# A change to a kernel

A Trainium2 kernel in raw Bass. Each change is traced through the code before it is run; then its result is given, and at the end why.

## The inputs

The reference program's inputs, by name, type and shape:

~~~text
L0_attn_x: float32 [2, 512, 256]
L0_attn_w_qkv: float32 [768, 256]
L0_attn_w_out: float32 [256, 256]
L0_ffn_Wg: float32 [16, 256]
L0_ffn_W1: float32 [16, 176, 256]
L0_ffn_W3: float32 [16, 176, 256]
L0_ffn_W2: float32 [16, 256, 176]
L0_ffn_Ws1: float32 [352, 256]
L0_ffn_Ws3: float32 [352, 256]
L0_ffn_Ws2: float32 [256, 352]
L0_c: float32 [2, 256]
L0_wmod: float32 [256, 1536]
L1_attn_Wq: float32 [256, 256]
L1_attn_bq: float32 [256]
L1_attn_Wk: float32 [16, 256]
L1_attn_bk: float32 [16]
L1_attn_Wv: float32 [16, 256]
L1_attn_bv: float32 [16]
L1_attn_Wo: float32 [256, 256]
L1_attn_bo: float32 [256]
L1_ffn_w12: float32 [8, 256, 256]
L1_ffn_w3: float32 [8, 256, 128]
L1_ffn_router_w: float32 [8, 256]
L1_ffn_expert_bias: float32 [8]
L1_ffn_sw1: float32 [1024, 256]
L1_ffn_sw2: float32 [1024, 256]
L1_ffn_sw3: float32 [256, 1024]
L1_c: float32 [2, 256]
L1_wmod: float32 [256, 1536]
~~~

## The kernel

This version passes the check below. Parts that the changes do not touch are left out, as marked.

~~~python
from contextlib import ExitStack
import numpy as np
import concourse.bass as bass
from concourse import mybir
F32 = mybir.dt.float32
F32R = mybir.dt.float32r
I32 = mybir.dt.int32
ACT = mybir.ActivationFunctionType
ALU = mybir.AluOpType
X = mybir.AxisListType.X
P = 128
B, S, D = 2, 512, 256
KC = D // P
NT = S // P
H, DH = 16, 16
UNITS = B * H
WIN = 64
KEYS0 = P + WIN
NEG = -2.0 ** 100
EPS = 1e-5
SCALE = DH ** -0.5
VW = 2 * DH
# ... lines 23 to 29 stand in the diff
SLOTS = 4
QUADS = UNITS // SLOTS
BQ = QUADS // B
WIDTH1 = [2 * P, 2 * P, 3 * P, 4 * P]
BANK1 = [(0, 0), (0, 2 * P), (1, 0), (2, 0)]
ORDER1 = [0, 1, 3, 2]
SPAN1 = sum((NT - kb) * P for kb in range(NT))
START1 = {kb: sum((NT - j) * P for j in ORDER1[:i]) for i, kb in enumerate(ORDER1)}
O_BANK = [6, 7]
SPAN0 = NT * KEYS0
# ... lines 40 to 53 left out
def build(nc, io, out):
    ctx = ExitStack()
    with ctx:
# ... lines 57 to 60 left out
        PS = ctx.enter_context(nc.psum_tensor("PS", [P, 8, 512], F32))
        q_scr = [nc.dram_tensor(f"q{l}_scr", [UNITS, ROWSM, S], F32, kind="Internal").ap() for l in range(2)]
        k0_scr = nc.dram_tensor("k0_scr", [UNITS, 2, DH, S], F32, kind="Internal").ap()
        k1_scr = nc.dram_tensor("k1_scr", [B, 2, DH, S], F32, kind="Internal").ap()
        x = sb("x", [P, B, NT, D])
        ident = sb("ident", [P, P])
        identR = sb("identR", [P, P], F32R)
        maskR = sb("maskR", [P, 5 * KEYS0 + 3 * P], F32R)
        mask0 = [maskR[:, 0:2 * KEYS0], maskR[:, KEYS0:3 * KEYS0]]
        mask0T = maskR[:, 3 * KEYS0:5 * KEYS0]
        mask1 = maskR[:, 5 * KEYS0:5 * KEYS0 + 2 * P]
# ... lines 72 to 119 left out
        nmx = sb("nmx", [P, UNITS * NT])
        mxT = [sb(f"mxT_{n}", [H * NT, B, P], F32R) for n in ("hi", "lo")]
# ... lines 122 to 163 left out
        modT_taken = sem("modT_taken")
# ... lines 165 to 175 left out
        qhi = sem("qhi")
        qlo = sem("qlo")
        v_taken = sem("v_taken")
        v1_taken = sem("v1_taken")
# ... lines 180 to 182 left out
        scr1_written = sem("scr1_written")
        k1_loaded = sem("k1_loaded")
# ... lines 185 to 196 left out
        at = []
        for l in range(2):
            at.append({n: sem(f"at{l}_{n}") for n in (
                "qk0", "qk1", "qk2", "qk3", "qm", "s", "mxd", "mt", "mhi", "mlo", "mw0", "mw1", "st", "p", "vs", "o", "oe",
                "rd", "on", "od", "oz", "oh", "ol")})
        ff = []
        for l in range(2):
            ff.append({n: sem(f"ff{l}_{n}") for n in (
                "w0", "w1", "hi_w", "split", "g", "u", "silu", "gu", "hid", "hi", "lo", "w2",
# ... lines 206 to 211 stand in the diff
        def store_maxima(eng, l, b):
            for part, done in ((0, "mhi"), (1, "mlo")):
                eng.wait_ge(at[l][done], b + 1)
                eng.dma_start(q_scr[l][b * H:(b + 1) * H, ROWS + part, :].rearrange("u (t q) -> u t q", q=P),
                              mxT[part][:, b, :].bitcast(F32)).then_inc(at[l][f"mw{b}"], 16)
        @block.sync
        def _(sp):
            def load(name, dst, src):
                sp.dma_start(dst, src).then_inc(loaded[name], 16)
            load("ct", ct[:, :, :, :], io["ct"])
            for b in range(B):
                load(f"x{b}", x[:, b, :, :], io["x"][b * S:(b + 1) * S, :].rearrange("(t p) d -> p t d", p=P))
            w0 = io["wmod0"].rearrange("(k p) n -> p k n", p=P)
            load("wmod0a", wmod[0][:, :, 0:2 * D], w0[:, :, 0:2 * D])
            load("ident", ident[:, :], io["ident"])
# ... lines 227 to 241 left out
            for n, (name, w) in enumerate((("wout0", OC), ("wq1", KC), ("wout1", OC))):
                if n:
                    sp.wait_ge(split, n)
                else:
                    sp.wait_ge(wqkv_ready, 1)
                load(name, w_flat[:, 0:w, :], io[name].rearrange("k p n -> p k n"))
            for b in range(B):
                for i, m in enumerate(ORDER0[b]):
                    u = b * H + 8 * (m % 2)
                    for part, done in ((0, qhi), (1, qlo)):
                        sp.wait_ge(done, 4 * b + i + 1)
                        src = qkR[part][:, m, :].bitcast(F32)
                        if m >= 2:
                            sp.dma_start(k0_scr[u:u + 8, part, :, :], src).then_inc(scr0_written[m], 16)
                        else:
                            for row in (2 * part, 2 * part + 1):
                                sp.dma_start(q_scr[0][u:u + 8, row * DH:(row + 1) * DH, :], src)\
                                    .then_inc(scr0_written[m], 16)
            def load_keys_major(l, u):
                s = u % SLOTS
                if u >= SLOTS:
                    sp.wait_ge(at[l]["st"], u - 3)
                sp.dma_start(qk[s][0:ROWSM, 0:S].bitcast(F32), q_scr[l][u, :, :]).then_inc(at[l][f"qk{s}"], 16)
                if l == 0:
                    rows = k0_scr[u, :, :, :].rearrange("r d t -> (r d) t")
                    for half in range(2):
                        sp.dma_start(qk[s][half * ROWS // 2:(half + 1) * ROWS // 2, S + WIN:].bitcast(F32), rows)\
                            .then_inc(at[l][f"qk{s}"], 16)
            def load_attention(l):
                for b in range(B):
                    sp.wait_ge(at[l][f"mw{b}"], 16 * 2)
                    for u in range(b * H, (b + 1) * H):
                        load_keys_major(l, u)
            store_maxima(sp, 0, 0)
            sp.wait_ge(consts, CONSTS)
            for m in range(4):
                sp.wait_ge(scr0_written[m], 16 * (4, 2)[m // 2] * B)
            load_attention(0)
            def load_ffn(l, p, s, i):
                if not (isinstance(p, int) and p == 0):
                    sp.wait_ge(ff[l]["split"], 2 * p + s - 1)
                sp.dma_start(fw[s][:, :], io[f"ffn{l}"][bass.ds(i, 1), :, :].rearrange("a p n -> (a p) n"))\
                    .then_inc(ff[l][f"w{s}"], 16)
            def load_ffn_all(l):
                for s in range(2):
                    load_ffn(l, 0, s, s)
                with sp.Fori(1, TILES[l] // 2) as p:
# ... lines 289 to 293 left out
            for b in range(B):
                for part, done in ((0, qhi), (1, qlo)):
                    sp.wait_ge(done, 4 * B + 3 * b + 3)
                    for c in range(KC):
                        u = b * H + 8 * c
                        for row in (2 * part, 2 * part + 1):
# ... lines 300 to 307 stand in the diff
            store_maxima(sp, 1, 0)
            sp.wait_ge(at[0]["st"], UNITS)
            load_attention(1)
            load_ffn_all(1)
            for b in range(B):
                for i in range(2):
                    sp.wait_ge(x_new, 2 * B * 3 + 2 * b + i + 1)
                    rows = slice(b * S + i * S // 2, b * S + (i + 1) * S // 2)
                    sp.dma_start(out[rows, :].rearrange("(t p) d -> p t d", p=P), x[:, b, 2 * i:2 * i + 2, :])\
                        .then_inc(out_written, 16)
            sp.wait_ge(out_written, 16 * 2 * B)
        @block.gpsimd
        def _(pool):
# ... lines 321 to 328 left out
            pool.wait_ge(loaded["ident"], 16)
            nc.gpsimd.tensor_copy(identR[:, :], ident[:, :]).then_inc(consts, 1)
            pool.wait_ge(loaded["mask"], 16)
            for to, (start, end) in ((0, (0, 2)), (2, (1, 3)), (4, (2, 5))):
                nc.gpsimd.tensor_copy(maskR[:, to * KEYS0:(to + end - start) * KEYS0],
                                      mask_raw[:, start * KEYS0:end * KEYS0]).then_inc(consts, 1)
# ... lines 335 to 339 left out
            for i, rows in enumerate([k1[ROWS:ROWSM, :, :]] + [t[ROWS:ROWSM, S + WIN:] for t in qk]):
# ... lines 341 to 343 left out
            for name, pair, raw in (("wout0", wout[0], w_flat[:, 0:OC, :]), ("wq1", wq1, w_flat[:, 0:KC, :]),
# ... lines 345 to 347 left out
                nc.gpsimd.tensor_tensor(pair[1][:, :, :], raw, pair[0][:, :, :].bitcast(F32), ALU.subtract)\
                    .then_inc(split, 1)
            def ge(s, value):
                if not (isinstance(value, int) and value <= 0):
                    pool.wait_ge(s, value)
            def take_values(g):
                if g >= 2:
                    pool.wait_ge(at[0]["o"], g - 1)
                for s in range(SLOTS):
                    nc.gpsimd.tensor_tensor(Vs[SLOTS * (g % 2) + s][:, :, 0:DH], V[:, :, SLOTS * g + s, :],
                                            zeroR[:, 0:NT * DH].bitcast(F32).rearrange("p (t d) -> p t d", d=DH), ALU.add)\
                        .then_inc(at[0]["vs"], 1)
            def out_low(l, g):
                pool.wait_ge(at[l]["oh"], g + 1)
                b, c = g // BQ, g % BQ
                nc.gpsimd.tensor_tensor(oT[b][1][:, c, :], oN, oT[b][0][:, c, :].bitcast(F32), ALU.subtract)\
                    .then_inc(at[l]["ol"], 1)
# ... lines 365 to 400 left out
        def _(pe):
            def ge(s, value):
                if not (isinstance(value, int) and value <= 0):
                    pe.wait_ge(s, value)
# ... lines 405 to 412 left out
            def shifts(l, j, bank):
                col = (0, 1, 3, 4)[j // 2] * D + (j % 2) * P
# ... lines 415 to 434 left out
            def gates(l):
                pe.wait_ge(scb_done, l + 1)
                if l == 0:
                    pe.wait_ge(loaded["wmod0b"], 16)
                    pe.wait_ge(v_taken, 2 * B)
                for g in range(2):
                    for b in range(B):
                        col = (2, 5)[g] * D
                        for k in range(KC):
                            ins = nc.tensor.matmul(PS[:, GATE_BANK[l] + g, b * D:(b + 1) * D],
                                                   scb[:, k * B + b, :],
                                                   wmod[l][:, k, col:col + D], start=k == 0, stop=k == KC - 1)
                ins.then_inc(mod_ps, 1)
            def norm_transposes(n):
                for b in range(B):
                    pe.wait_ge(xn_ready[b], n + 1)
                    if n == 0:
                        pe.wait_ge(loaded["ident"], 16)
                    if n == 2 and b == 0:
                        pe.wait_ge(gate_taken, 4)
                    if b == 1 and n < 3:
                        pe.wait_ge((modT_taken, modT_taken, shifts1_taken)[n], (1, 2, 1)[n])
# ... lines 457 to 463 left out
            def project0(b, m):
# ... lines 465 to 471 left out
                bank = BANK0[b][m]
                if m < 4:
                    product(PS[:, bank, :], lambda a, c: wqkv[a][:, c, m * P:(m + 1) * P],
                            lambda a, c: hR[a][:, c, b, :], KC).then_inc(proj, 1)
                    return
                for j in range(2):
                    t = 2 * (m - 4) + j
                    ins = product(PS[:, bank, j * D:(j + 1) * D], lambda a, c: hR[a][:, c, b, t * P:(t + 1) * P],
# ... lines 480 to 482 left out
            def project1(b, m):
# ... lines 484 to 491 left out
                bank = BANKS1[b][m]
                if m < 2:
                    ins = product(PS[:, bank, :], lambda a, c: wq1[a][:, c, m * P:(m + 1) * P],
                                  lambda a, c: hR[a][:, c, b, :], KC)
                elif m == 2:
                    for c in range(KC):
                        ins = nc.tensor.matmul(PS[:, bank, :], wkv1[:, c, 0:P], hF[:, c, b, :],
                                               start=c == 0, stop=c == KC - 1)
                else:
                    for t in range(NT):
                        for c in range(KC):
                            ins = nc.tensor.matmul(PS[:, bank, t * DH:(t + 1) * DH], hF[:, c, b, t * P:(t + 1) * P],
                                                   wkv1[:, c, P:], start=c == 0, stop=c == KC - 1)
                ins.then_inc(proj, 1)
# ... lines 506 to 518 stand in the diff
                                               k[:, t * P - before:(t + 1) * P], start=False, stop=True,
                                               skip_group_check=True)
# ... lines 521 to 530 stand in the diff
                    ins = nc.tensor.matmul(PS[:, bank, col + qt * P:col + WIDTH1[qt]], identR[:, :],
                                           mask1[:, 0:diagonal], start=False, stop=True, skip_group_check=True)
                    if qt:
                        ins.then_inc(a["s"], 1)
# ... lines 535 to 543 stand in the diff
                if l == 0:
# ... lines 545 to 575 stand in the diff
                                               qk[s][:, kb * P:kb * P + KEYS0], start=False, stop=True,
                                               skip_group_check=True)
                    ins.then_inc(a["st"], 1)
# ... lines 579 to 585 stand in the diff
                                           skip_group_check=True)
                ins.then_inc(a["st"], 1)
            def values(l, g):
# ... lines 589 to 594 stand in the diff
                for kb in range(NT):
                    for s in range(SLOTS):
                        slot = SLOTS * (g % 2) + s
                        if l == 0:
                            col, n = kb * KEYS0, min(KEYS0, S - kb * P)
                            v = Vs[slot][:, kb, :]
                        else:
                            col, n = START1[kb], S - kb * P
                            v = V1[:, kb, g // BQ, :]
                        ins = nc.tensor.matmul(PS[s * VW:(s + 1) * VW, O_BANK[g % 2], kb * P:kb * P + n], v,
                                               probs[l][slot][:, col:col + n],
                                               start=kb == 0, stop=kb == NT - 1, skip_group_check=True,
                                               tile_position=(0, s * VW))
                ins.then_inc(a["o"], 1)
            def project_out(l, b, chunks, first, tiles=range(NT)):
                for t in tiles:
                    dst = PS[:, Y_BANK[b] + t // 2, (t % 2) * D:(t % 2 + 1) * D]
                    for c in chunks:
                        for i, (a, w) in enumerate(PASSES):
                            start = first and c == chunks[0] and i == 0
                            ins = nc.tensor.matmul(dst, oT[b][a][:, c, t * P:(t + 1) * P], wout[l][w][:, c, :],
                                                   start=start, stop=c == OC - 1 and i == len(PASSES) - 1,
                                                   skip_group_check=not first)
# ... lines 618 to 639 stand in the diff
                project_out(l, 0, range(OC), True, (0,))
            def next0(*ms):
                return [lambda m=m: project0(1, m) for m in ms]
            for m in range(6):
# ... lines 644 to 646 left out
            def out_projection(l):
                zero(*range(Y_BANK[1], Y_BANK[1] + 2))
                project_out(l, 0, range(OC), True, range(1, NT))
                pe.wait_ge(at[l]["ol"], QUADS - 1)
                project_out(l, 1, range(OC - 1), False)
                pe.wait_ge(at[l]["ol"], QUADS)
# ... lines 653 to 664 left out
            def combine_rows(l):
                pe.wait_ge(cp_ready, l + 1)
                for b in range(B):
                    for t in range(NT):
                        ins = nc.tensor.transpose(PS[0:SELK, 6 + b, t * P:(t + 1) * P], cparts[:, b, t, :], ident[:, :])
# ... lines 670 to 678 left out
            def zero(*banks):
                for bank in banks:
                    nc.tensor.matmul(PS[:, bank, :], zeroR[:, :], maskR[:, 0:S], start=True, stop=True)
            def ffn(l):
# ... lines 683 to 739 left out
                with pe.Fori(2, TILES[l] // 2) as p:
# ... lines 741 to 754 left out
            ffn(0)
            shifts1()
            gates(1)
            norm_transposes(2)
# ... lines 759 to 765 stand in the diff
            zero(0, 1, 2, 3)
            logits(1)
            ffn(1)
        @block.scalar
        def _(act):
            def ge(s, value):
                if not (isinstance(value, int) and value <= 0):
                    act.wait_ge(s, value)
            act.wait_ge(loaded["ct"], 16)
            nc.scalar.activation(sc[:, :, :, :], ct[:, :, :, :], ACT.Silu).then_inc(sc_done, 1)
            def gates(l):
                act.wait_ge(mod_ps, (3, 5)[l])
                bank = GATE_BANK[l]
                for g in range(2):
                    nc.scalar.activation(gate[:, l, g, :, :].rearrange("p b d -> p (b d)"), PS[:, bank + g, :],
                                         ACT.Copy, scale=2.0).then_inc(gate_taken, 1)
            def norm(n):
# ... lines 783 to 788 left out
                for b in range(B):
                    if b:
                        act.wait_ge(xt_ready, 2 * n + 2)
                        act.wait_ge(modT_taken, (1, 2, 4, 4)[n])
# ... lines 793 to 796 left out
                    for c in range(KC):
                        act.wait_ge(h_ready[b], 2 * n + c + 1)
                        nc.scalar.activation(hR[0][:, c, b, :], hF[:, c, b, :], ACT.Copy).then_inc(hi_ready, 1)
            act.wait_ge(loaded["wqkv"], 16)
            nc.scalar.activation(wqkv[0][:, :, :], w_raw[:, :, :], ACT.Copy).then_inc(wqkv_high, 1)
            norm(0)
            def mask_q(l, b, g, s):
                a = at[l]
                u = 4 * g + s
                ge(a["s"], (2, 3)[l] * (u - 3))
                head = g - BQ * b
                nc.scalar.activation(qm[s][:, :], qkR[0][:, bass.ds(head // 2, 1), :].rearrange("p m t -> p (m t)").bitcast(F32),
                                     ACT.Copy, scale=headmask[:, bass.ds(4 * head + s, 1)]).then_inc(a["qm"], 1)
            def mask_first(l, b):
                act.wait_ge(qhi, (0, 4 * B)[l] + (4, 3)[l] * b + 2)
# ... lines 812 to 825 stand in the diff
                for i in range(2):
                    act.wait_ge(proj, 6 * b + 4 + i + 1)
                    for j in range(2):
                        ins = nc.scalar.activation(
                            V[:, 2 * i + j, b * H:(b + 1) * H, 0:DH],
                            PS[:, 4 + 2 * b + i, j * D:(j + 1) * D].rearrange("p (h d) -> p h d", d=DH), ACT.Copy)
                    ins.then_inc(v_taken, 1)
            for m in range(4):
                act.wait_ge(proj, m + 1)
                nc.scalar.activation(qkR[0][:, m, :], PS[:, m, :], ACT.Copy, scale=SCALE if m < 2 else 1.0).then_inc(qhi, 1)
            mask_first(0, 0)
            take_v(0)
            for m in range(4):
# ... lines 839 to 845 stand in the diff
                    act.wait_ge(scr0_written[m], 16 * (4, 2)[m // 2])
                    act.wait_ge(q0F_ready, m + 1)
                    nc.scalar.activation(qkR[0][:, m, :], q0F[:, m, :], ACT.Copy).then_inc(qhi, 1)
            q0_high(ORDER0[1][:2])
            mask_first(0, 1)
# ... lines 851 to 879 stand in the diff
                    act.wait_ge(cT_ps, 2 * l + b + 1)
                    nc.scalar.activation(cT[:, b, :], PS[0:SELK, 6 + b, :], ACT.Copy).then_inc(cT_ready, 1)
            def take_table(l):
                for i in range(HALVES[l] * B):
                    act.wait_ge(cB_ps, l * HALVES[0] * B + i + 1)
                    nc.scalar.activation(cB[i % B][i // B], PS[:, 6 + i % B, :], ACT.Copy).then_inc(cB_ready, 1)
            def weights_high(l, p, s):
                f = ff[l]
                i = 2 * p + s
                ge(f[f"w{s}"], 16 * (p + 1))
                if isinstance(i, int) and i < 2:
                    if l:
                        act.wait_ge(ff[0]["w2"], 2 * TILES[0])
                else:
                    ge(f["w2"], 2 * (i - 1))
                nc.scalar.activation(fwR[s][0], fw[s][:, :], ACT.Copy).then_inc(f["hi_w"], 1)
            def ffn(l):
                f = ff[l]
                def silu(u, b):
                    ge(f["g"], u + 1)
                    nc.scalar.activation(gact[b], PS[:, 4, :], ACT.Silu).then_inc(f["silu"], 1)
                def high(u, b):
                    ge(f["w2"], u - 1)
                    nc.scalar.activation(hidR[b][0], hid[b], ACT.Copy).then_inc(f["hi"], 1)
                def early_unit(u, b):
                    ge(f["early_hid"], u - 1)
                    silu(u, b)
                    ge(f["early_hid"], u + 1)
                    high(u, b)
                def unit(u, b, routed):
                    if isinstance(u, int) and u < EU + B:
                        ge(f["early_hid"], u - 1)
                    else:
                        ge(f["gu"], u - 1 - EU)
                    silu(u, b)
                    if routed:
                        ge(f["hid"], u + 1 - 2 * SHT[l])
                    else:
                        ge(f["gu"], u + 1 - EU)
                    high(u, b)
                def pair(p, one, following, kind=None, beside=(None, None)):
                    for s in range(2):
                        for b in range(B):
# ... lines 923 to 927 left out
                            if s == 0 and beside[b]:
                                beside[b](l)
# ... lines 930 to 933 left out
                pair(1, unit, True, beside=(take_rows, take_table))
                for start, end in SPANS[l]:
                    with act.Fori(start, end - (end == pairs)) as p:
# ... lines 937 to 945 left out
            nc.scalar.activation(ez[:, :, :], lg[:, :, :], ACT.Exp).then_inc(ez_ready, 1)
            ffn(0)
            act.wait_ge(mod_ps, 4)
            nc.scalar.activation(modT[:, 1, :, :].rearrange("p j b -> p (j b)"), PS[:, 7, 8 * B:2 * 8 * B], ACT.Copy)\
                .then_inc(shifts1_taken, 1)
            gates(1)
# ... lines 952 to 954 left out
            nc.scalar.activation(bqs[:, :], bq[:, :], ACT.Copy, scale=SCALE).then_inc(act_order, 1)
            act.wait_ge(act_order, 1)
            def take_q1(b, m):
                act.wait_ge(proj, 6 * B + 4 * b + m + 1)
                bank = ((0, 1, 2), (7, 6, 7))[b][m]
                bias, scale = (bqs[:, m:m + 1], SCALE) if m < KC else (bk[:, :], 1.0)
                nc.scalar.activation(qF[:, m, :], PS[:, bank, :], ACT.Identity, bias=bias, scale=scale).then_inc(qF_ready, 1)
            def q1_high(b, m):
                act.wait_ge(qF_ready, 3 * b + m + 1)
                nc.scalar.activation(qkR[0][:, m, :], qF[:, m, :], ACT.Copy).then_inc(qhi, 1)
            for m in range(3):
                take_q1(0, m)
                q1_high(0, m)
            mask_first(1, 0)
# ... lines 969 to 983 stand in the diff
            norm(3)
            act.wait_ge(lg_ps, 2)
            nc.scalar.activation(ez[:, :, 0:EXPERTS[1]],
# ... lines 987 to 990 left out
        def _(dve):
# ... lines 992 to 996 left out
            def ge(s, value):
                if not (isinstance(value, int) and value <= 0):
                    dve.wait_ge(s, value)
            tt, ts, stt = nc.vector.tensor_tensor, nc.vector.tensor_scalar, nc.vector.scalar_tensor_tensor
# ... lines 1001 to 1014 left out
            def norm(n):
# ... lines 1016 to 1021 left out
                for _ in range(3):
                    then(tt(w, r, r, ALU.mult))
# ... lines 1024 to 1029 left out
                if n == 0:
                    dve.wait_ge(wqkv_high, 1)
                    tt(wqkv[1][:, :, :], w_raw[:, :, :], wqkv[0][:, :, :].bitcast(F32), ALU.subtract).then_inc(wqkv_ready, 1)
# ... lines 1033 to 1039 left out
                for b in range(B):
                    for c in range(KC):
                        dve.wait_ge(hi_ready, 2 * (2 * n + b) + c + 1)
                        tt(hR[1][:, c, b, :], hF[:, c, b, :], hR[0][:, c, b, :].bitcast(F32), ALU.subtract)\
                            .then_inc(hl_ready, 1)
            flatT = modT[:, :, :, :].rearrange("p l j b -> p (l j b)")
            def first_modulation():
# ... lines 1047 to 1049 left out
                ts(scales, scales, 1.0, None, ALU.add).then_inc(modT_taken, 1)
                dve.wait_ge(modT_taken, 1)
            def modulation_rest0():
# ... lines 1053 to 1055 left out
                ts(scales, scales, 1.0, None, ALU.add).then_inc(modT_taken, 1)
                dve.wait_ge(modT_taken, 2)
            def modulation1():
                dve.wait_ge(shifts1_taken, 1)
                for j in (2, 6):
                    scales = modT[:, 1, j:j + 2, :]
                    ts(scales, scales, 1.0, None, ALU.add).then_inc(modT_taken, 1)
                dve.wait_ge(modT_taken, 4)
            def gate_steps(l):
                g = gate[:, l, :, :, :].rearrange("p g b d -> p (g b d)")
                dve.wait_ge(gate_taken, 2 * (l + 1))
                then(ts(gsign, g, 0.0, 0.5, ALU.is_ge, ALU.subtract))
                then(stt(g, g, -1.0, g, ALU.mult, ALU.max))
                then(stt(g, g, 0.5, gsign, ALU.max, ALU.mult))
            for b in range(B):
                dve.wait_ge(loaded[f"x{b}"], 16)
                statistics(b, range(NT))(b + 1)
            norm(0)
# ... lines 1074 to 1080 stand in the diff
                        nc.vector.tensor_reduce(nmx[:, bass.ds(NT * u + 2 * i, 2)],
                                                PS[:, 2 * h + i, 0:2 * KEYS0].rearrange("p (t k) -> p t k", k=KEYS0),
                                                X, ALU.max, negate=True).then_inc(a["mxd"], 1)
                    return
                for bank, qt, k, w in ((0, 0, 2, 2 * P), (1, 2, 1, 3 * P), (2, 3, 1, 4 * P)):
                    ge(a["s"], 3 * u + bank + 1)
                    nc.vector.tensor_reduce(nmx[:, bass.ds(NT * u + qt, k)],
                                            PS[:, 3 * h + bank, 0:k * w].rearrange("p (t k) -> p t k", k=w),
                                            X, ALU.max, negate=True).then_inc(a["mxd"], 1)
# ... lines 1090 to 1096 stand in the diff
                blocks = oF.rearrange("p (j c) -> p j c", c=VW)
                dve.wait_ge(a["o"], g + 1)
                nc.vector.transpose(oF, PS[:, O_BANK[g % 2], :]).then_inc(a["oe"], 1)
                dve.wait_ge(a["oe"], g + 1)
                nc.vector.reciprocal(rden[:, :], blocks[:, :, DH]).then_inc(a["rd"], 1)
                dve.wait_ge(a["rd"], g + 1)
                tt(blocks[:, :, 0:DH], blocks[:, :, 0:DH], rden[:, :].unsqueeze(2).to_broadcast([P, NT * VW // 8, DH]),
                   ALU.mult).then_inc(a["on"], 1)
                dve.wait_ge(a["on"], g + 1)
                ge(a["ol"], g)
                nc.vector.transpose(oN, oF).then_inc(a["od"], 1)
                dve.wait_ge(a["od"], g + 1)
                if l:
                    nc.vector.memset(oN[:, 0:1], 0.0).then_inc(a["oz"], 1)
                    dve.wait_ge(a["oz"], g + 1)
                nc.vector.tensor_copy(oT[g // BQ][0][:, g % BQ, :], oN).then_inc(a["oh"], 1)
# ... lines 1113 to 1139 stand in the diff
            def gated(l, which, banks, done, count):
                n = 2 * l + which
                aggregate = None
                for k in range(2 * B):
# ... lines 1144 to 1147 left out
                    tt(tmp, y, gate[:, l, which, b, :].unsqueeze(1).to_broadcast([P, 2, D]), ALU.mult).then_inc(y_gated, 1)
# ... lines 1149 to 1151 left out
                    tt(x[:, b, 2 * i:2 * i + 2, :], x[:, b, 2 * i:2 * i + 2, :], tmp, ALU.add).then_inc(x_new, 1)
# ... lines 1153 to 1157 left out
            def add_output_bias():
                dve.wait_ge(loaded["bo"], 16)
                gated_bias = ytmp[:, 0:B, :]
                then(tt(gated_bias, gate[:, 1, 0, :, :], bo[:, :].unsqueeze(1).to_broadcast([P, B, D]), ALU.mult))
                for b in range(B):
                    ins = tt(x[:, b, :, :], x[:, b, :, :], gated_bias[:, b, :].unsqueeze(1).to_broadcast([P, NT, D]), ALU.add)
# ... lines 1164 to 1166 left out
            def early_product(l, u):
                f = ff[l]
                ge(f["early_lo"], u - 1)
                dve.wait_ge(f["silu"], u + 1)
                dve.wait_ge(f["u"], u + 1)
                tt(hid[u % 2], gact[u % 2], PS[:, 5, :], ALU.mult).then_inc(f["early_hid"], 1)
            def ranks(values, k, m, tril, beside=lambda i: None):
                A, Bv = cmpA[:, :, 0:m, 0:m], cmpB[:, :, 0:m, 0:m]
                shape = [P, B * NT, m, m]
                own = values.unsqueeze(3).to_broadcast(shape)
                other = values.unsqueeze(2).to_broadcast(shape)
                tt(A, other, own, ALU.is_gt)
                beside(0)
                then(tt(Bv, other, own, ALU.is_equal))
# ... lines 1181 to 1187 left out
            def combine_parts(c, E):
# ... lines 1189 to 1192 left out
                tt(rows[:, :, 16:16 + E], c, hi, ALU.subtract).then_inc(cp_ready, 1)
            def router0():
# ... lines 1195 to 1199 left out
                tt(lg[:, :, :], raw, r4[0][:, :].unsqueeze(2).to_broadcast([P, T, E]), ALU.subtract).then_inc(z_ready, 1)
# ... lines 1201 to 1232 left out
            def ffn(l):
                f = ff[l]
                def unit(u, b, half):
# ... lines 1236 to 1239 left out
                    tt(hid[b] if half is None else gu[b], gact[b], PS[:, 5, :], ALU.mult).then_inc(f["gu"], 1)
                    if half is not None:
                        ge(f["gu"], u + 1 - EU)
                        tt(hid[b], gu[b], cB[b][half], ALU.mult).then_inc(f["hid"], 1)
                    ge(f["hi"], u + 1)
                    tt(hidR[b][1], hid[b], hidR[b][0].bitcast(F32), ALU.subtract).then_inc(f["lo"], 1)
                def pair(p, kind):
                    for s in range(2):
                        half = (s + SHT[l]) % HALVES[l] if routed(l, kind, s) else None
                        for b in range(B):
                            if half is not None and isinstance(p, int) and b == 0:
# ... lines 1251 to 1254 left out
                for start, end in SPANS[l]:
                    with dve.Fori(start, end) as p:
# ... lines 1257 to 1271 left out
            def q1_low(b):
                for m in range(3):
                    dve.wait_ge(qhi, 4 * B + 3 * b + m + 1)
                    tt(qkR[1][:, m, :], qF[:, m, :], qkR[0][:, m, :].bitcast(F32), ALU.subtract).then_inc(qlo, 1)
            def take_v1(b):
                dve.wait_ge(proj, 6 * B + 4 * b + 4)
                tt(V1[:, :, b, 0:DH], PS[:, (3, 6)[b], 0:NT * DH].rearrange("p (t d) -> p t d", d=DH),
                   bv[:, :].unsqueeze(1).to_broadcast([P, NT, DH]), ALU.add).then_inc(v1_taken, 1)
            q1_low(0)
# ... lines 1281 to 1292 stand in the diff
            norm(3)
            router1()
            ffn(1)
def shape_tables():
    q = np.arange(P)[:, None]
    c = np.arange(KEYS0)[None, :]
    band = (c >= q) & (c <= q + WIN)
    later = np.where(band, 0.0, NEG)
    first = np.where(band & (c >= WIN), 0.0, NEG)
    causal = np.where(np.arange(P)[None, :] < q, 0.0, NEG)
    bandT = np.where((c >= q) & (c <= q + WIN), 0.0, NEG)
    mask = np.concatenate([first, later, bandT, causal, np.full((P, P), NEG), causal.T], 1).astype(np.float32)
    headmask = (q // DH == np.arange(H)[None, :] % (P // DH)).astype(np.float32)
# ... lines 1306 to 1309 left out
    return {"ident": np.eye(P, dtype=np.float32), "mask": mask, "tri": np.ascontiguousarray(tri),
# ... lines 1311 to 1313 left out
def by_output_rows(w):
    w = np.pad(w.T.reshape(H, DH, D), ((0, 0), (0, VW - DH), (0, 0)))
# ... lines 1316 to 1324 left out
def kernel(**inputs):
# ... lines 1326 to 1329 left out
    arrays = {
        "x": i["L0_attn_x"].reshape(B * S, D),
# ... lines 1332 to 1354 left out
~~~

## The check

Each version is built for the chip and then run in the instruction-level simulator with its race detector on. The run must end, and the outputs must be finite and agree with the reference within bounds. A version can fail by a data race, a semaphore race, a deadlock, NaN or inf, wrong values, a read of memory that it has not written, or a refusal by the build. The simulator fills memory that was never written with NaN and refuses most reads of bytes that still belong to an earlier tile.

## Change 1, to the kernel above

~~~diff
--- before.py
+++ after.py
@@ -23,7 +23,8 @@
 OC = H * VW // P
 ROWS = 4 * DH
 ROWSM = ROWS + 2
-MAX_BANK = [4, 6]
+MAX_BANK = [[4, 0], [6, 6]]
+LEAD = 8
 Y_BANK = [0, 2]
 LOGIT_BANK = 5
 GATE_BANK = [6, 5]
@@ -206,6 +207,10 @@
                 "early_hid", "early_lo")})
         ORDER0 = ((0, 1, 2, 3), (0, 2, 1, 3))
         SPANS = [[(2, TILES[0] // 2)], [(2, SHT[1] // 2), (SHT[1] // 2, TILES[1] // 2)]]
+        def key_bank(l, u):
+            if l == 0:
+                return 2 + 2 * (u % 2)
+            return 3 if u < LEAD else 3 * (u % 2)
         def routed(l, p, s):
             return 2 * p + s >= SHT[l]
         block = ctx.enter_context(nc.Block())
@@ -300,8 +305,7 @@
                             sp.dma_start(q_scr[1][u:u + 8, row * DH:(row + 1) * DH, :], qkR[part][:, c, :].bitcast(F32))\
                                 .then_inc(scr1_written, 16)
                     sp.dma_start(k1_scr[b, part, :, :], qkR[part][0:DH, 2, :].bitcast(F32)).then_inc(scr1_written, 16)
-            sp.wait_ge(scr1_written, 16 * 10 * B)
-            for b in range(B):
+                sp.wait_ge(scr1_written, 16 * 10 * (b + 1))
                 for r in range(2):
                     sp.dma_start(k1[32 * r:32 * r + 32, b, :].bitcast(F32),
                                  k1_scr[b, :, :, :].rearrange("l r t -> (l r) t")).then_inc(k1_loaded, 16)
@@ -506,13 +510,14 @@
             def scores(l, g, s, b):
                 a = at[l]
                 u = 4 * g + s
+                alone = isinstance(u, int) and u >= H + LEAD
                 ge(a["qm"], u + 1)
                 if l == 0:
                     k = qkR[0][:, bass.ds(2 + (g - BQ * b) // 2, 1), :].rearrange("p m t -> p (m t)")
                     for t in range(NT):
-                        bank, col = 2 * (s % 2) + t // 2, (t % 2) * KEYS0
+                        bank, col = (0 if alone else 2 * (s % 2)) + t // 2, (t % 2) * KEYS0
                         if t % 2 == 0:
-                            ge(a["mxd"], 2 * (u - 2) + t // 2 + 1)
+                            ge(a["mxd"], 2 * (u - 1 if alone else u - 2) + t // 2 + 1)
                             nc.tensor.matmul(PS[:, bank, 0:2 * KEYS0], identR[:, :], mask0[t // 2], start=True, stop=True)
                         before = WIN * (t > 0)
                         ins = nc.tensor.matmul(PS[:, bank, col + WIN - before:col + KEYS0], qm[s][:, t * P:(t + 1) * P],
@@ -521,10 +526,14 @@
                         if t % 2:
                             ins.then_inc(a["s"], 1)
                     return
-                ge(a["mxd"], 3 * (u - 1))
+                if not alone:
+                    ge(a["mxd"], 3 * (u - 1))
                 for qt in range(NT):
                     bank, col = BANK1[qt]
-                    bank += 3 * (s % 2)
+                    if alone:
+                        pe.wait_ge(a["mxd"], 3 * (u - 1) + bank + 1)
+                    else:
+                        bank += 3 * (s % 2)
                     diagonal = WIDTH1[qt] - qt * P
                     nc.tensor.matmul(PS[:, bank, col:col + WIDTH1[qt]], qm[s][:, qt * P:(qt + 1) * P],
                                      qkR[0][:, 2, 0:WIDTH1[qt]], start=True, stop=True)
@@ -535,9 +544,8 @@
             def max_rows(l, b):
                 a = at[l]
                 pe.wait_ge(a["mxd"], (2, 3)[l] * H * (b + 1))
-                if b:
-                    pe.wait_ge(a["mlo"], 1)
-                nc.tensor.transpose(PS[0:H * NT, MAX_BANK[l], 0:P], nmx[:, b * H * NT:(b + 1) * H * NT], ident[:, :])\
+                bank = MAX_BANK[l][b]
+                nc.tensor.transpose(PS[0:H * NT, bank, 0:P], nmx[:, b * H * NT:(b + 1) * H * NT], ident[:, :])\
                     .then_inc(a["mt"], 1)
             def maxima_pass(l, beside):
                 pe.wait_ge(consts, CONSTS)
@@ -545,31 +553,40 @@
                     pe.wait_ge(qlo, 4)
                 else:
                     pe.wait_ge(v1_taken, 1)
-                for b in range(B):
-                    pe.wait_ge(qhi, (4, 6)[b] if l == 0 else 4 * B + 3 * (b + 1))
+                pe.wait_ge(qhi, 4 if l == 0 else 4 * B + 3)
+                for s in range(SLOTS):
+                    scores(l, 0, s, 0)
+                    for work in beside[0][s]:
+                        work()
+                with pe.Fori(1, BQ) as g:
                     for s in range(SLOTS):
-                        scores(l, BQ * b, s, b)
-                        for work in beside[b][s]:
-                            work()
-                    if b:
-                        if l:
-                            pe.wait_ge(v1_taken, 2)
-                        max_rows(l, 0)
-                        if l == 0:
-                            pe.wait_ge(qhi, 4 * B)
-                    with pe.Fori(BQ * b + 1, BQ * (b + 1)) as g:
-                        for s in range(SLOTS):
-                            scores(l, g, s, b)
-                max_rows(l, 1)
+                        scores(l, g, s, 0)
+                pe.wait_ge(qhi, 6 if l == 0 else 4 * B + 6)
+                for s in range(SLOTS):
+                    scores(l, BQ, s, 1)
+                    for work in beside[1][s]:
+                        work()
+                if l:
+                    pe.wait_ge(v1_taken, 2)
+                max_rows(l, 0)
+                if l == 0:
+                    pe.wait_ge(qhi, 4 * B)
+                for u in range(H + SLOTS, H + LEAD):
+                    scores(l, u // SLOTS, u % SLOTS, 1)
             def keys_major(l, u):
                 a = at[l]
                 s, b = u % SLOTS, u // H
                 pe.wait_ge(a[f"qk{s}"], (48, 16)[l] * (u // SLOTS + 1))
-                if u >= 2:
-                    pe.wait_ge(a["p"], u - 1)
+                first = key_bank(l, u)
+                if u:
+                    ge(a["p"], u - 1 if first != key_bank(l, u - 1) else u)
+                if u == 0:
+                    pe.wait_ge(a["mxd"], (2, 3)[l] * (H + LEAD))
+                if l and u == LEAD:
+                    pe.wait_ge(a["mxd"], 3 * UNITS)
                 if l == 0:
                     for kb in range(NT):
-                        bank, col = 2 * (s % 2) + kb // 2, (kb % 2) * KEYS0
+                        bank, col = first + kb // 2, (kb % 2) * KEYS0
                         if kb % 2 == 0:
                             nc.tensor.matmul(PS[:, bank, 0:2 * KEYS0], identR[:, :], mask0T, start=True, stop=True)
                         ins = nc.tensor.matmul(PS[:, bank, col:col + KEYS0], qk[s][:, S + WIN + kb * P:S + WIN + (kb + 1) * P],
@@ -579,7 +596,7 @@
                     return
                 for kb in ORDER1:
                     n = (NT - kb) * P
-                    bank, col = 3 * (s % 2) + START1[kb] // S, START1[kb] % S
+                    bank, col = first + START1[kb] // S, START1[kb] % S
                     nc.tensor.matmul(PS[:, bank, col:col + n], k1[:, b, kb * P:(kb + 1) * P], qk[s][:, kb * P:S],
                                      start=True, stop=True)
                     ins = nc.tensor.matmul(PS[:, bank, col:col + P], identR[:, :], mask1T, start=False, stop=True,
@@ -589,6 +606,8 @@
                 a = at[l]
                 if g >= 2:
                     pe.wait_ge(a["oe"], g - 1)
+                if l and g == 2:
+                    pe.wait_ge(a["mlo"], B)
                 if l == 0:
                     pe.wait_ge(a["vs"], SLOTS * (g + 1))
                 pe.wait_ge(a["p"], SLOTS * (g + 1))
@@ -618,22 +637,22 @@
                     if t % 2 and chunks[-1] == OC - 1:
                         ins.then_inc(y_ps, 1)
             def values_pass(l):
-                for s in range(2):
-                    keys_major(l, s)
                 if l == 0:
                     shifts_rest0()
                     gates(0)
-                pe.wait_ge(at[l]["mlo"], B)
-                if l == 0:
+                    pe.wait_ge(modT_taken, 2)
                     pe.wait_ge(gate_taken, 2)
-                for s in range(2, SLOTS):
-                    keys_major(l, s)
-                for g in range(1, QUADS):
-                    keys_major(l, SLOTS * g)
-                    keys_major(l, SLOTS * g + 1)
-                    values(l, g - 1)
-                    keys_major(l, SLOTS * g + 2)
-                    keys_major(l, SLOTS * g + 3)
+                for u in range(UNITS):
+                    if u < LEAD:
+                        scores(l, BQ + (LEAD + u) // SLOTS, u % SLOTS, 1)
+                    if l and u % H == 0:
+                        pe.wait_ge(k1_loaded, 16 * 2 * (u // H + 1))
+                    keys_major(l, u)
+                    if u == LEAD:
+                        pe.wait_ge(at[l]["oe"], 1)
+                        max_rows(l, 1)
+                    if u >= SLOTS and u % SLOTS == 1:
+                        values(l, u // SLOTS - 1)
                 values(l, QUADS - 1)
                 pe.wait_ge(split, (1, 3)[l])
                 pe.wait_ge(at[l]["ol"], BQ)
@@ -759,7 +778,6 @@
             for m in range(4):
                 project1(0, m)
             maxima_pass(1, ([[lambda m=m: project1(1, m)] for m in range(4)], [[]] * SLOTS))
-            pe.wait_ge(k1_loaded, 16 * 2 * B)
             values_pass(1)
             out_projection(1)
             norm_transposes(3)
@@ -812,14 +830,18 @@
                 act.wait_ge(loaded["headmask"], 16)
                 for s in range(SLOTS):
                     mask_q(l, b, BQ * b, s)
-            def mask_rest(l, b):
-                with act.Fori(BQ * b + 1, BQ * (b + 1)) as g:
+            def mask_rest(l):
+                with act.Fori(1, BQ) as g:
                     for s in range(SLOTS):
-                        mask_q(l, b, g, s)
+                        mask_q(l, 0, g, s)
+            def mask_lead(l):
+                for u in range(H + SLOTS, H + LEAD + SLOTS):
+                    mask_q(l, 1, u // SLOTS, u % SLOTS)
             def max_high(l, b):
                 a = at[l]
                 act.wait_ge(a["mt"], b + 1)
-                nc.scalar.activation(mxT[0][:, b, :], PS[0:H * NT, MAX_BANK[l], 0:P], ACT.Copy).then_inc(a["mhi"], 1)
+                bank = MAX_BANK[l][b]
+                nc.scalar.activation(mxT[0][:, b, :], PS[0:H * NT, bank, 0:P], ACT.Copy).then_inc(a["mhi"], 1)
                 if b:
                     store_maxima(act, l, b)
             def take_v(b):
@@ -839,7 +861,7 @@
                 act.wait_ge(proj, 6 + m + 1)
                 nc.scalar.activation(q0F[:, m, :], PS[:, (5, 6, 7, 5)[m], :], ACT.Copy, scale=SCALE if m < 2 else 1.0)\
                     .then_inc(q0F_ready, 1)
-            mask_rest(0, 0)
+            mask_rest(0)
             act.wait_ge(at[0]["s"], 2 * H)
             def q0_high(ms):
                 for m in ms:
@@ -851,29 +873,32 @@
             q0_high(ORDER0[1][2:])
             take_v(1)
             max_high(0, 0)
-            mask_rest(0, 1)
-            max_high(0, 1)
+            mask_lead(0)
             def exponentials(l, u):
                 a = at[l]
-                g, h, slot = u // SLOTS, u % 2, u % (2 * SLOTS)
+                g, slot, first = u // SLOTS, u % (2 * SLOTS), key_bank(l, u)
                 if g >= 2 and u % SLOTS == 0:
                     act.wait_ge(a["o"], g - 1)
                 act.wait_ge(a["st"], u + 1)
                 if l == 0:
                     nc.scalar.activation(
                         probs[l][slot][:, 0:SPAN0].rearrange("p (a k) -> p a k", k=2 * KEYS0),
-                        PS[:, 2 * h:2 * h + 2, 0:2 * KEYS0], ACT.Exp)\
+                        PS[:, first:first + 2, 0:2 * KEYS0], ACT.Exp)\
                         .then_inc(a["p"], 1)
                     return
-                flat = PS[:, 3 * h:3 * h + 3, :].rearrange("p a q -> p (a q)")
+                flat = PS[:, first:first + 3, :].rearrange("p a q -> p (a q)")
                 nc.scalar.activation(probs[l][slot][:, 0:SPAN1], flat[:, 0:SPAN1], ACT.Exp).then_inc(a["p"], 1)
             def attention(l):
                 if l == 0:
+                    gates(0)
                     act.wait_ge(split, 3)
+                act.wait_ge(qlo, (4 * B, 4 * B + 3 * B)[l])
                 for u in range(UNITS):
                     exponentials(l, u)
-                    if l == 0 and u == 1:
-                        gates(0)
+                    if u < SLOTS:
+                        mask_q(l, 1, BQ + BQ - 1, u)
+                    if u == LEAD:
+                        max_high(l, 1)
             attention(0)
             def take_rows(l):
                 for b in range(B):
@@ -969,15 +994,14 @@
             act.wait_ge(qlo, 4 * B + 3)
             for m in range(3):
                 take_q1(1, m)
-            mask_rest(1, 0)
+            mask_rest(1)
             act.wait_ge(scr1_written, 16 * 10)
             act.wait_ge(at[1]["s"], 3 * H)
             for m in range(3):
                 q1_high(1, m)
             mask_first(1, 1)
             max_high(1, 0)
-            mask_rest(1, 1)
-            max_high(1, 1)
+            mask_lead(1)
             attention(1)
             for i in range(2):
                 weights_high(1, 0, i)
@@ -1074,7 +1098,7 @@
             def maxima(l, g, s):
                 a = at[l]
                 u = 4 * g + s
-                h = s % 2
+                h = 0 if isinstance(u, int) and u >= H + LEAD else s % 2
                 if l == 0:
                     for i in range(2):
                         ge(a["s"], 2 * u + i + 1)
@@ -1090,7 +1114,8 @@
             def max_low(l, b):
                 a = at[l]
                 dve.wait_ge(a["mhi"], b + 1)
-                tt(mxT[1][:, b, :], PS[0:H * NT, MAX_BANK[l], 0:P], mxT[0][:, b, :].bitcast(F32), ALU.subtract)\
+                bank = MAX_BANK[l][b]
+                tt(mxT[1][:, b, :], PS[0:H * NT, bank, 0:P], mxT[0][:, b, :].bitcast(F32), ALU.subtract)\
                     .then_inc(a["mlo"], 1)
             def outputs(l, g):
                 a = at[l]
@@ -1113,27 +1138,35 @@
             def maxima_first(l, b):
                 for s in range(SLOTS):
                     maxima(l, BQ * b, s)
-            def maxima_rest(l, b):
-                with dve.Fori(BQ * b + 1, BQ * (b + 1)) as g:
+            def maxima_rest(l):
+                with dve.Fori(1, BQ) as g:
                     for s in range(SLOTS):
                         maxima(l, g, s)
+            def maxima_lead(l):
+                for u in range(H + SLOTS, H + LEAD):
+                    maxima(l, u // SLOTS, u % SLOTS)
             def outputs_pass(l):
-                for g in range(QUADS):
-                    outputs(l, g)
+                for u in range(UNITS):
+                    if u < LEAD:
+                        maxima(l, BQ + (LEAD + u) // SLOTS, u % SLOTS)
+                    if u == LEAD:
+                        max_low(l, 1)
+                    if u >= SLOTS and u % SLOTS == 1:
+                        outputs(l, u // SLOTS - 1)
+                outputs(l, QUADS - 1)
             for m in range(4):
                 dve.wait_ge(qhi, m + 1)
                 stt(qkR[1][:, m, :], PS[:, m, :], SCALE if m < 2 else 1.0, qkR[0][:, m, :].bitcast(F32),
                     ALU.mult, ALU.subtract).then_inc(qlo, 1)
             maxima_first(0, 0)
-            maxima_rest(0, 0)
+            maxima_rest(0)
             for i, m in enumerate(ORDER0[1]):
                 dve.wait_ge(qhi, 4 + i + 1)
                 tt(qkR[1][:, m, :], q0F[:, m, :], qkR[0][:, m, :].bitcast(F32), ALU.subtract).then_inc(qlo, 1)
             maxima_first(0, 1)
             spread_silu(0)
             max_low(0, 0)
-            maxima_rest(0, 1)
-            max_low(0, 1)
+            maxima_lead(0)
             modulation_rest0()
             gate_steps(0)
             outputs_pass(0)
@@ -1281,12 +1314,11 @@
             take_v1(0)
             maxima_first(1, 0)
             take_v1(1)
-            maxima_rest(1, 0)
+            maxima_rest(1)
             q1_low(1)
             maxima_first(1, 1)
             max_low(1, 0)
-            maxima_rest(1, 1)
-            max_low(1, 1)
+            maxima_lead(1)
             add_output_bias()
             outputs_pass(1)
             add_attention(1)
~~~

### Trace

1. Hunks in order.
- Constants: `MAX_BANK` becomes [[4, 0], [6, 6]], and `LEAD` = 8 is added.
- `key_bank`: layer 0 gives bank 2 or 4; layer 1 gives 3 for u < 8, then 3*(u%2).
- SP: the `scr1_written` wait and the k1 loads on `k1_loaded` move inside the `for b` loop.
- `scores`: `alone` units use banks 0.. with new `mxd` waits.
- `max_rows`: bank per b, and the `mlo` wait is gone.
- `maxima_pass`: unrolled, and it stops at unit 23.
- `keys_major`: new banks and waits. `values`: an `mlo` wait at g = 2 in layer 1.
- `values_pass`: interleaves scores 24..31, keys, `max_rows` and values, with `k1_loaded` waits per b.
- ACT: `mask_lead`, later masks, `gates(0)`, a `qlo` wait, `max_high` at u = 8.
- DVE: `maxima` uses h = 0 for late units; `maxima_lead`; `outputs_pass` interleaved.

2. Unit numbering. UNITS = 32, H = 16, BQ = 4. `scores(l, BQ + (LEAD + u) // SLOTS, u % SLOTS, 1)` gives g = 6, s = 0, unit 24 at u = 0, and g = 7, s = 3, unit 31 at u = 7. `maxima_pass` covers 0..15, 16..19 and 20..23. DVE covers the same sequence. ACT masks 16..19, 20..27 in `mask_lead`, then 28..31 at u = 0..3. No unit is missed.

3. Do the masks deadlock? Unit 27 waits `s` ≥ 2*24 = 48 in layer 0, which is unit 23, scored in `maxima_pass`. Unit 28 waits 50, unit 24's scores, which PE issues before `keys_major(0)`; exponential 0 needs `st` 1 anyway. Unit 31 waits for unit 27's scores, issued before `keys_major(3)`. There is no cycle.

4. Layer 0 banks. Unit 24 uses banks 0 and 1 after `mxd` ≥ 47 and 48; unit 22 was the last user there and finished at 46. Unit 25 waits 49 and 50, exactly unit 24's reductions. `keys_major(0)` writes 2 and 3 after `mxd` ≥ 48, which covers unit 23. For u = 2, p ≥ 1 frees banks 2 and 3; for u = 31, p ≥ 30 frees 4 and 5.

5. Could keys unit 1 overwrite bank 4 while `max_high(0,0)` or `max_low(0,0)` reads it? DVE reads it before `maxima_lead`, and PE has waited `mxd` ≥ 48; DVE itself waited `mhi` ≥ 1. Bank 5's q0F reader on ACT precedes `v_taken`, which `gates` awaits. The banks of `shifts_rest0` are left out; `pe.wait_ge(modT_taken, 2)` stands before the keys.

6. Layer 1 banks. Unit 24 waits `mxd` ≥ 70, 70, 71, 72 for its four query tiles; unit 22 left banks 0..2 at 69. Unit 25 waits 73 for bank 0, unit 24's first reduction. Keys 0 uses 3..5 after `mxd` ≥ 72. Keys 1 waits p ≥ 1, since the bank repeats. Keys 8 uses bank 0 after `mxd` ≥ 96. Keys 9 waits p ≥ 8, meaning unit 7 has left bank 3. Keys 10 waits p ≥ 9, meaning unit 8 has left bank 0.

7. Second maxima transpose. Layer 0 writes bank 0 after `mxd` ≥ 64; later writers come after `ol` ≥ 4, which follows DVE `outputs(3)`, after `max_low(0,1)`. Layer 1 writes bank 6 after `oe` ≥ 1, when values(0) has been taken out; values(1) uses bank 7, and values(2) waits `mlo` ≥ 2. Values(1,0) at u = 5 in bank 6 follows `max_low(1,0)` through `mxd` ≥ 72.

8. Is there a cycle around u = 8? DVE `outputs(0)` at u = 5 waits `o` ≥ 1, which PE gives at u = 5. PE then needs `mxd` 96 from DVE units 30 and 31, which DVE reaches after `outputs(0)`. ACT exponential 8 needs `st` 9 and `o` 1, then `mt` 2. DVE waits `mhi` 2, then gives `mlo` 2, and ACT stores on `mw1`. SP needs `mw1` only for u = 16. All of this advances.

9. `scr1_written`: each b gives 2*(2*2 + 1) = 10 stores in SP's printed lines, so SP waits 160 and then 320. Can b = 1 stores fill the 160? SP issues them only after its own 160 wait, and ACT's `q1_high(1, m)` also follows its own 160 wait. That count is unambiguous.

10. `k1_loaded`: b = 0 issues two loads, `.then_inc(k1_loaded, 16)` each, total 32; b = 1 issues two more, total 64. The old PE line waited `16 * 2 * B` = 64, which only all four loads could meet. The new line is `pe.wait_ge(k1_loaded, 16 * 2 * (u // H + 1))`, so PE waits 32 at u = 0 and 64 at u = 16. Can b = 1's loads be in flight at the first wait?

11. SP after the b = 0 loads waits `qhi` and `qlo` for b = 1 (up to 8 + 6 = 14), issues ten stores, waits `scr1_written` ≥ 320, and issues the b = 1 loads. No printed SP line waits for `k1_loaded` ≥ 32. `qhi` 14 comes from ACT while PE is still before unit 16's scores, and `qlo` 14 from DVE `q1_low(1)`; neither depends on `k1_loaded`. So the b = 1 loads may be issued before PE reaches its wait of 32.

12. Does one issuing queue order them? The Trainium skill (DMA page) says completion is not FIFO per issuing engine, and that two DMAs in flight sharing one semaphore let early engine completions of the later one fill the count while the earlier one has not fully landed. A value of 32 can therefore mix b = 0 and b = 1 increments, and PE then reads `k1[:, 0, ...]` with no proof that the load has landed. In contrast, `mw0` and `mw1` are separate semaphores, and each `qk{s}` reload waits for `st`. Does another edge save it? The waits of 160 and 320 concern stores, not these loads. None is printed.

13. Remaining places. Layer 1's q loads come after 320. The k1 destination slices for b = 0 and b = 1 are disjoint. The `zero` banks 2 and 3 follow p ≥ 32. The aliasing of `probs` with `qkR` or `qm` cannot be judged, since those lines are left out; the added `qlo` wait covers the DVE readers of q0F and qF. All new operands keep legal engines and memories.

14. Weighing. Banks and queues close by steps 4 to 8. The one open place is the wait of 32 on `k1_loaded`, which both batches' DMAs can satisfy. In time the b = 0 loads probably land much earlier, so the values would probably be right, but a detector that judges by ordering should object. The same hole could be named a data race on `k1`; the ambiguous wait is the more direct name. Forecast: a semaphore race in layer 1.

Verdict before the run: it fails with a semaphore race (chance of passing: 22 in 100).

### Result

The version passed the check.

## Why change 1 passed

A near version failed with a data race:

~~~text
PsumBankConflict: PSUM bank conflict (core 0): PE WRITE(PS) and the earlier Activation READ(PS) both use PSUM bank 3, partitions 0-31, and nothing orders them: the earlier instruction is Activation instruction #300 and engine PE is only synchronized with Activation instructions through #297.
Prior Instruction I-4036 : ACT Activation wait:S[at1_st]>=1 out=[dt.float32@pr0_set:[[1280, 128], [1, 1280]]] in=[dt.float32@PS_set+1536:[[4096, 128], [1, 1280]], 0, 1, 0] func=ActivationFunctionType.Exp  update:S[at1_p]++1
[cut]
~~~

From that version to this one (the hunks that bear on the fault; 6 others are left out):

~~~diff
--- before.py
+++ after.py
@@ -579,6 +579,6 @@
                 pe.wait_ge(a[f"qk{s}"], (48, 16)[l] * (u // SLOTS + 1))
                 first = key_bank(l, u)
-                if u >= 2:
-                    pe.wait_ge(a["p"], u - 1 if first != key_bank(l, u - 1) else u)
+                if u:
+                    ge(a["p"], u - 1 if first != key_bank(l, u - 1) else u)
                 if u == 0:
                     pe.wait_ge(a["mxd"], (2, 3)[l] * (H + LEAD))
~~~

The easiest place to break is unit 1 of layer 1. `return 3 if u < LEAD else 3 * (u % 2)` gives units 0 to 7 the same start bank, 3, so each `keys_major` overwrites what the previous unit's Exp reads. The passing line is `ge(a["p"], u - 1 if first != key_bank(l, u - 1) else u)` under `if u:`. At u = 1 it waits for p ≥ 1, which is unit 0's Exp.

The near version had `if u >= 2:`, so unit 1 had no such wait. Its message fits exactly: the Activation waits `S[at1_st]>=1`, reads 1280 columns from offset 1536 = 3 * 512, and PE writes bank 3 unordered with it. In layer 0, unit 1 uses bank 4 after bank 2, so the call becomes `ge(a["p"], 0)` and emits no wait. The deciding rule, two engines on one PSUM bank and quadrant must be ordered, is in the message and on the PSUM page.

The other moved resources also close. `max_rows(1, 1)` enters bank 6 after `oe` ≥ 1, and `values` for g = 2 waits for `mlo` ≥ 2. Unit 8 enters bank 0 after `mxd` ≥ 96, and unit 9 returns to bank 3 after p ≥ 8.

On a chip. No chip run of this version is shown, and a pass in the simulator leaves that open.

The trace in hindsight. Step 12 went wrong: "A value of 32 can therefore mix b = 0 and b = 1 increments". It assumed that the `scr1_written` waits say nothing about the k1 loads. Between the b = 0 and b = 1 loads, SP issues the b = 1 stores and waits for `16 * 10 * (b + 1)` = 320.

The DMA page says that a completion increment lands only after every earlier write from that SDMA engine, across its queues. The store to `k1_scr[b, part, :, :]` has 16 rows and likely uses all 16 engines, so 320 implies that the b = 0 loads and their increments have landed before the b = 1 loads are issued. The page's warning concerns two DMAs in flight together, and these are not. The engine count is derived from the page, not run. The simulator output does not say which ordering its detector used.

Step 11's "may be issued before PE reaches its wait of 32" is true but does not create the mix. Step 6 did visit unit 1 and closed it correctly with p ≥ 1.

To carry over. When two DMA batches share a semaphore, check whether a full wait on DMAs issued between them on the same queue, covering the same engines, keeps them from being in flight together. When a bank rotation becomes a fixed bank, check the wait of the very first reuse, here u = 1.
